# Two transformer layers: self-attention, cross-attention and mixture of experts

A Trainium2 kernel in raw Bass, and a series of changes to it. Each change is traced through the code, then its result is given.

Each trip of `Fori(0, TURNS)` takes two groups of four batches through two layers, one attention stage `n` per layer, group, attention kind and batch. The tensor engine runs a pipeline over the stages: `scores1` feeds `row_max` on the vector engine, `shift_rows` transposes the negated maxima, `shift_copy` appends them to the queries, and `scores2`, `exps` and `values` form the softmax sums. Expert work is cut into pieces that `pieces(n, g)` places in four slots per stage. The engines share eight PSUM banks: `MB` is bank 4 for transposes, `PB` is bank 5 for projections, and the scores take banks 0, 1, 6 and 7. Semaphores, most of which count per turn and many per stage, order the hand-overs between engines.

## The inputs

The reference program's inputs, by name, type and shape:

~~~text
x: float32 [16, 128, 128]
ctx_1024: float32 [16, 128, 128]
mask_BxSxS_ik0: int32 [16, 128, 128]
mask_BxSxS2_if1: int32 [16, 128, 128]
L0_xattn_sa_wq: float32 [128, 128]
L0_xattn_sa_bq: float32 [128]
L0_xattn_sa_wk: float32 [128, 128]
L0_xattn_sa_bk: float32 [128]
L0_xattn_sa_wv: float32 [128, 128]
L0_xattn_sa_bv: float32 [128]
L0_xattn_sa_wo: float32 [128, 128]
L0_xattn_sa_bo: float32 [128]
L0_xattn_ca_wq: float32 [128, 128]
L0_xattn_ca_bq: float32 [128]
L0_xattn_ca_wk: float32 [128, 128]
L0_xattn_ca_bk: float32 [128]
L0_xattn_ca_wv: float32 [128, 128]
L0_xattn_ca_bv: float32 [128]
L0_xattn_ca_wo: float32 [128, 128]
L0_xattn_ca_bo: float32 [128]
L0_xattn_r_w: float32 [128, 8]
L0_xattn_r_b: float32 [8]
L0_xattn_e_w1: float32 [8, 128, 512]
L0_xattn_e_b1: float32 [8, 512]
L0_xattn_e_w2: float32 [8, 512, 128]
L0_xattn_e_b2: float32 [8, 128]
L0_xattn_n1_g: float32 [128]
L0_xattn_n1_b: float32 [128]
L0_xattn_n2_g: float32 [128]
L0_xattn_n2_b: float32 [128]
L0_xattn_n3_g: float32 [128]
L0_xattn_n3_b: float32 [128]
L1_xattn_norm1_w: float32 [128]
L1_xattn_norm2_w: float32 [128]
L1_xattn_norm3_w: float32 [128]
L1_xattn_sa_wq: float32 [128, 128]
L1_xattn_sa_wk: float32 [128, 128]
L1_xattn_sa_wv: float32 [128, 128]
L1_xattn_sa_wo: float32 [128, 128]
L1_xattn_ca_wq: float32 [128, 128]
L1_xattn_ca_wk: float32 [128, 128]
L1_xattn_ca_wv: float32 [128, 128]
L1_xattn_ca_wo: float32 [128, 128]
L1_xattn_gate_w: float32 [8, 128]
L1_xattn_exp_w1: float32 [8, 512, 128]
L1_xattn_exp_w2: float32 [8, 128, 512]
L1_xattn_sh_w1: float32 [512, 128]
L1_xattn_sh_w2: float32 [128, 512]
~~~

## The kernel

This version passes the check below. Parts that the changes do not touch are left out, as marked.

~~~python
from contextlib import ExitStack
import concourse.bass as bass
from concourse import mybir
F32 = mybir.dt.float32
F32R = mybir.dt.float32r
BF16 = mybir.dt.bfloat16
I32 = mybir.dt.int32
ALU = mybir.AluOpType
ACT = mybir.ActivationFunctionType
AX = mybir.AxisListType
B, S, D = 16, 128, 128
H, HD = 16, 8
E0, E1, HID = 8, 9, 512
NE = 8
GB = 4
GROUPS = B // GB
T = GB * S
HC = HID // 128
HALF = H // 2
SR = 32
KR = HALF * HD + SR
LSTEPS = 2 * GB
PHASES = 4
STEPS = PHASES * LSTEPS
TURNS = GROUPS // 2
SLOTS = 4
L0_SLOTS = 11
SCALE = float(HD) ** -0.5
EPS = 1e-5
NEG = -65504.0
BIG = 1e30
ROWS = ["sa_bv", "ca_bv", "sa_bo", "ca_bo", "n1_g", "n1_b", "n2_g", "n2_b", "n3_g", "n3_b"]
COLS = ["n1_g", "n1_b", "n2_g", "n2_b", "norm1_w", "norm2_w", "norm3_w"]
class Signal:
    def __init__(self, sem, per):
        self.sem, self.per = sem, per
    def at(self, turn, k):
        return turn * self.per + k
def moe_first(m):
    return sum((E0, E1)[j // 2] for j in range(m))
def moe_pieces(l):
    n = (E0, E1)[l]
    out = [("h", 0, c) for c in range(HC)]
    for e in range(1, n):
        h, y = [("h", e, c) for c in range(HC)], [("y", e - 1, b) for b in range(GB)]
        if l == 0 and e == 2:
            out += [h[0], ("gt",), h[1], ("b2",), h[2], y[0], h[3], *y[1:]]
        else:
            out += [p for pair in zip(h, y) for p in pair]
    return out + [("y", n - 1, b) for b in range(GB)]
def moe_slots(m):
    first = SLOTS * (LSTEPS * (m + 1) + 1) + SLOTS - 1
    return first, (L0_SLOTS if m < 2 else SLOTS * (STEPS + 2) - first)
def moe_plan():
    plan = {}
# ... lines 56 to 63 left out
def two_layers(nc, x_tok, x_feat, ctx_feat, m_self, m_selfT, m_cross, m_crossT, att_w, w1_0, w2_0,
# ... lines 65 to 67 left out
    with ctx:
        def sb(name, shape, dt=F32):
            return ctx.enter_context(nc.sbuf_tensor(name, shape, dt))
        def sig(name, per):
            return Signal(ctx.enter_context(nc.semaphore(name)), per)
        WA = sb("WA", [128, 16, 128])
        W1 = [sb("W1a", [128, E0, HID]), sb("W1b", [128, E1, HID])]
        W2 = [sb("W2a", [128, E0, HC, D]), sb("W2b", [128, E1, HC, D])]
        GW = sb("GW", [128, 2, NE])
        RV = sb("RV", [128, len(ROWS) * D + NE])
        CV = sb("CV", [128, len(COLS)])
        CR = sb("CR", [128, 1])
        C64 = sb("C64", [64, 8])
        QB = sb("QB", [64, 4])
        B1 = sb("B1", [128, E0, HC])
        B2 = sb("B2", [NE, D])
        ID = sb("ID", [128, 128])
        IDB = sb("IDB", [128, 128], BF16)
        HM = sb("HM", [64, HALF])
        BEF = sb("BEF", [128, NE, NE])
        BS = sb("BS", [128, 2, D])
        EXPN = sb("EXPN", [128, 3])
        TICK = sb("TICK", [128, 3])
        Xin = sb("Xin", [128, GB, D])
        XFin = sb("XFin", [128, T])
        CF = [sb(f"CF{i}", [128, T]) for i in range(2)]
        X = [sb(f"X{i}", [128, GB, D]) for i in range(2)]
        XA = sb("XA", [128, T])
        XB = sb("XB", [128, T])
        XH = [sb(f"XH{i}", [128, T], F32R) for i in range(2)]
        XL = [sb(f"XL{i}", [128, T], F32R) for i in range(2)]
        XT = sb("XT", [128, 2, D])
        MI = sb("MI", [128, 2, GB, S], I32)
        MA = [sb(f"MA{i}", [128, 4, GB, S], BF16) for i in range(2)]
        MZ = sb("MZ", [128, 2, S])
        MF = sb("MF", [128, 2, GB, 4])
        K9 = sb("K9", [64, 2, 2, S])
        KX = [sb(f"KX{i}", [KR, H, S]) for i in range(3)]
        KB = sb("KB", [KR, H, S], BF16)
        Q9 = [sb(f"Q9{i}", [KR, 2, S]) for i in range(4)]
        QS = [sb(f"QS{i}", [KR, 2, S], BF16) for i in range(4)]
        VA = [sb(f"VA{i}", [128, H, HD + 1]) for i in range(4)]
        MX = sb("MX", [128, 2, H])
        NM = sb("NM", [128, 2, 2, SR])
        PT = sb("PT", [128, 2, 4, S])
        CA = sb("CA", [128, 2, H])
        CE = sb("CE", [128, 2, H])
        OT = sb("OT", [128, 2, 4, S])
        CW = sb("CW", [128, 2, H, HD + 1])
        OW = sb("OW", [128, H, HD + 1])
        RS = sb("RS", [128, 2, H])
        AN = sb("AN", [128, 2, D])
        AT = sb("AT", [128, 2, S])
        RR = sb("RR", [128, 2, D])
        BN = sb("BN", [128, 2, 6])
        MV = sb("MV", [128, 2, 2])
        SQ = sb("SQ", [128, D])
        SS = sb("SS", [128, 2])
        RE = sb("RE", [128, 2])
        RD = sb("RD", [128, 2])
        YN = sb("YN", [128, 2, D])
        YG = sb("YG", [128, D])
        JB = sb("JB", [128, GB, 6])
        JM = sb("JM", [128, GB, 2])
        JS = sb("JS", [128, GB])
        JE = sb("JE", [128, GB])
        JD = sb("JD", [128, 2, GB])
        JT = sb("JT", [128, GB, D])
        WH = sb("WH", [128, 2, HID], F32R)
        WL = sb("WL", [128, 2, HID], F32R)
        HT = sb("HT", [128, 2, HC, T])
        LG = sb("LG", [128, GB, NE])
        LM = sb("LM", [128, GB])
        LZ = sb("LZ", [128, GB, NE])
        LE = sb("LE", [128, GB, NE])
        GT = sb("GT", [128, GB, NE, NE])
        EQ = sb("EQ", [128, GB, NE, NE])
        RK = sb("RK", [128, GB, NE])
        GE = sb("GE", [128, GB, NE])
        GS = sb("GS", [128, GB])
        GR = sb("GR", [128, GB])
        G = sb("G", [128, GB, NE])
        GTT = JT[0:NE]
        bank = [ctx.enter_context(nc.psum_tensor(f"bank{i}", [128, 512], F32)) for i in range(8)]
        OB, TB, MB, PB = bank[2:6]
        PK, PV, PQ = PB[0:64, 0:256], PB[:, 256:384], PB[0:64, 0:256]
        S1_TWO, S2_TWO = LSTEPS + 2, LSTEPS + 1
        def s1_bank(n, g):
            return bank[(0, 7)[g % 2]] if n < S1_TWO else bank[0]
        def s2_bank(n, g):
            return bank[(1, 6)[g % 2]] if n < S2_TWO else bank[1]
        def h_bank(m, e, c):
            return bank[(6, 0, 1, 2)[c] if m == 3 else (6, 7)[c % 2] if e == 0 else 6]
        def y_bank(m, e):
            return bank[(7, 3)[e % 2]] if m == 3 else bank[7]
# ... lines 163 to 175 left out
        EX = moe_first(4)
        pk = sig("pk", N)
        pq = sig("pq", N)
        s1 = sig("s1", 4 * N)
        nmt = sig("nmt", N)
        s2 = sig("s2", 4 * N)
# ... lines 182 to 251 left out
        def row(name):
            i = ROWS.index(name)
            return RV[:, i * D:(i + 1) * D]
        def col(name):
            i = COLS.index(name)
            return CV[:, i:i + 1]
        def stage(n):
            ph, s = divmod(n, LSTEPS)
            return ph // 2, ph % 2, s // GB, s % GB
        def tok(t, b):
            return t[:, b * S:(b + 1) * S]
        def q_input(n):
            l, g, a, b = stage(n)
            return tok([[XFin, XB], [XA, XB]][l][a], b)
        def kv_input(n):
            l, g, a, b = stage(n)
            return tok(CF[g] if a else [XFin, XA][l], b)
        def hidden_done(m, k):
            return (hr, HC * E0 * (m % 2) + k) if m < 2 else (hs, HC * E1 * (m % 2) + k)
        plan = moe_plan()
        def pieces(n, g):
            return plan.get(SLOTS * n + g, ())
        def ends(n):
            return [m for m in range(2) if (sum(moe_slots(m)) - 1) // SLOTS == n]
# ... lines 276 to 279 left out
        def _(sp):
# ... lines 281 to 284 left out
            def x_load(g):
                sp.dma_start(Xin[:], x_tok[:, bass.ds(g * GB, GB), :]).then_inc(x_in.sem, 16)
            def xf_load(g):
                sp.dma_start(XFin[:], x_feat[:, bass.ds(g * T, T)]).then_inc(xf_in.sem, 16)
            def c_load(g, half):
                sp.dma_start(CF[half][:], ctx_feat[:, bass.ds(g * T, T)])\
                    .then_inc(c_in[half].sem, 16)
            def m_load(g, a):
                for i, m in enumerate(((m_self, m_selfT), (m_cross, m_crossT))[a]):
                    sp.dma_start(MI[:, i], m[:, bass.ds(g * GB, GB), :]).then_inc(m_in.sem, 16)
# ... lines 295 to 308 left out
            for l, (a, b) in enumerate(((w1_0, w2_0), (w1_1, w2_1))):
# ... lines 310 to 312 left out
                if l == 0:
                    c_load(1, 1)
            def turn(it, more):
                group = 2 * it
                sp.wait_ge(x0.sem, x0.at(it, 1))
# ... lines 318 to 344 left out
            with sp.Fori(0, TURNS - 1) as it:
                turn(it, True)
            turn(TURNS - 1, False)
            for g in range(2):
                sp.wait_ge(out_done[g].sem, out_done[g].at(TURNS, 16))
        N_CONST = 11
        @block.tensor
        def _(pe):
# ... lines 353 to 356 left out
            with pe.Fori(0, TURNS) as it:
                def w_of(n):
                    l, g, a, b = stage(n)
                    return (2 * l + a) * 4
                def proj_kv(n):
                    l, g, a, b = stage(n)
                    if l == 0 and a == 0 and b == 0:
                        pe.wait_ge(xf_in.sem, xf_in.at(it, 16 * (g + 1)))
                    if l == 0 and a == 1 and b == 0:
                        pe.wait_ge(c_in[g].sem, c_in[g].at(it, 16))
                    if l == 1 and a == 0 and b == 0:
                        pe.wait_ge(jxc.sem, jxc.at(it, g + 1))
                    if n:
                        pe.wait_ge(qs.sem, qs.at(it, n))
                    w = w_of(n)
                    for h in range(2):
                        pe.matmul(PK[:, h * S:(h + 1) * S], WA[:, w + 1, h * 64:h * 64 + 64],
                                  kv_input(n), start=True, stop=True)
                    pe.matmul(PV, kv_input(n), WA[:, w + 2, :], start=True, stop=True)\
                        .then_inc(pk.sem, 1)
                def proj_q(n):
                    l, g, a, b = stage(n)
                    pe.wait_ge(va.sem, va.at(it, n + 1))
                    if n - 2 >= N0:
                        pe.wait_ge(cw.sem, cw.at(it, n - 2 - N0 + 1))
                    if a == 1:
                        pe.wait_ge(xtc.sem, xtc.at(it, n - GB + 1))
                    w = w_of(n)
                    for h in range(2):
                        mm = pe.matmul(PQ[:, h * S:(h + 1) * S], WA[:, w, h * 64:h * 64 + 64],
                                       q_input(n), start=True, stop=True)
                    mm.then_inc(pq.sem, 1)
                def scores1(n, g):
                    l, gr_, a, b = stage(n)
                    if g == 0:
                        pe.wait_ge(kb.sem, kb.at(it, n + 1))
                        pe.wait_ge(qs.sem, qs.at(it, n + 1))
                        if n == 2 * LSTEPS or n == 3 * LSTEPS:
                            pe.wait_ge(ma.sem, ma.at(it, 2 * gr_ + 2))
                    q = 4 * n + g
                    free = q if n >= S1_TWO else q - 1
                    if free > 0:
                        pe.wait_ge(mx.sem, mx.at(it, free))
                    o = s1_bank(n, g)
                    if l:
                        pe.matmul(o[:], IDB[:],
                                  MA[gr_][:, 2 * a, b:b + 1, :].broadcast_to((128, 4, S)),
                                  start=True, stop=False, skip_group_check=True)
                    pe.matmul(o[:], QS[n % 4][:, g // 2, :], KB[:, 4 * g:4 * g + 4, :],
                              start=not l, stop=True, skip_group_check=True).then_inc(s1.sem, 1)
                def shift_rows(n):
                    pe.wait_ge(nm.sem, nm.at(it, n + 1))
                    if n == 1:
                        pe.wait_ge(nmc.sem, nmc.at(it, 1))
                    if n == 2:
                        pe.wait_ge(atc.sem, atc.at(it, 1))
                    if n >= 3:
                        pe.wait_ge(xtc.sem, xtc.at(it, n - 2))
                    for h in range(2):
                        mm = pe.transpose(MB[0:SR, h * S:(h + 1) * S], NM[:, n % 2, h, :], ID[:])
                    mm.then_inc(nmt.sem, 1)
                def scores2(n, g):
                    l, gr_, a, b = stage(n)
                    q = 4 * n + g
                    if g == 0:
                        pe.wait_ge(kx.sem, kx.at(it, n + 1))
                        pe.wait_ge(nmc.sem, nmc.at(it, n + 1))
                    free = q if n >= S2_TWO else q - 1
                    if free > 0:
                        pe.wait_ge(ex.sem, ex.at(it, free))
                    o = s2_bank(n, g)
                    if l:
                        pe.matmul(o[:], IDB[:],
                                  MA[gr_][:, 2 * a + 1, b:b + 1, :].broadcast_to((128, 4, S)),
                                  start=True, stop=False, skip_group_check=True)
                    for j in range(4):
                        mm = pe.matmul(o[:, j * S:(j + 1) * S], KX[n % 3][:, 4 * g + j, :],
                                       Q9[n % 4][:, g // 2, :], start=not l, stop=True,
                                       skip_group_check=True)
                    mm.then_inc(s2.sem, 1)
                def values(n, g):
                    pe.wait_ge(ex.sem, ex.at(it, 4 * n + g + 1))
                    if g == 0:
                        pe.wait_ge(va.sem, va.at(it, n + 1))
                        if n:
                            pe.wait_ge(otc.sem, otc.at(it, n))
                    for j in range(4):
                        mm = pe.matmul(OB[32 * j:32 * j + HD + 1, g * S:(g + 1) * S],
                                       VA[n % 4][:, 4 * g + j, :], PT[:, g % 2, j, :],
                                       start=True, stop=True, skip_group_check=True)
                    mm.then_inc(av.sem, 1)
                def masked_values(n):
                    l, g, a, b = stage(n)
                    pe.wait_ge(mz.sem, mz.at(it, n - N0 + 1))
                    pe.wait_ge(va.sem, va.at(it, min(n + 3, N)))
# ... lines 452 to 454 left out
                    pe.matmul(PB[:, 0:H * (HD + 1)], MZ[:, n % 2, :],
                              VA[n % 4][:].rearrange("p h d -> p (h d)"), start=True, stop=True)\
                        .then_inc(wz.sem, 1)
                def token_major(n):
# ... lines 459 to 471 left out
                def out_proj(n):
                    pe.wait_ge(atc.sem, atc.at(it, n + 1))
                    pe.matmul(TB[:, 0:128], AT[:, n % 2, :], WA[:, w_of(n) + 3, :],
                              start=True, stop=True).then_inc(zo.sem, 1)
                def feature_major(n):
                    pe.wait_ge(yn.sem, yn.at(it, n + 1))
                    if n + 1 < N:
                        pe.wait_ge(atc.sem, atc.at(it, n + 2))
                    else:
                        pe.wait_ge(xtc.sem, xtc.at(it, n))
                    pe.transpose(MB[:, 0:128], YN[:, n % 2, :], ID[:]).then_inc(xtt.sem, 1)
                def layer_input(m):
                    pe.wait_ge(jy.sem, jy.at(it, m + 1))
                    for b in range(GB):
                        mm = pe.transpose(bank[6][:, b * 128:(b + 1) * 128], JT[:, b, :], ID[:])
                    mm.then_inc(jxt.sem, 1)
                def logits(m):
                    l, g = divmod(m, 2)
                    pe.wait_ge(xl.sem, xl.at(it, (m + 1) * GB))
                    if m == 0:
                        pe.wait_ge(mx.sem, mx.at(it, 4 * S1_TWO))
                        pe.wait_ge(ex.sem, ex.at(it, 4 * S2_TWO))
                    else:
# ... lines 495 to 503 left out
                    if m == 3:
                        pe.wait_ge(mx.sem, mx.at(it, 4 * N))
                        pe.wait_ge(ex.sem, ex.at(it, 4 * N))
                        pe.wait_ge(otc.sem, otc.at(it, N))
# ... lines 508 to 524 left out
                def expert_out(m, e, b):
# ... lines 526 to 537 left out
                    for c in range(HC):
                        mm = pe.matmul(y_bank(m, e)[:, b * 128:(b + 1) * 128],
                                       HT[:, e % 2, c, b * 128:(b + 1) * 128],
                                       W2[l][:, e, c, :], start=(c == 0), stop=(c == HC - 1),
                                       skip_group_check=True)
                    if b == GB - 1:
                        mm.then_inc(yt.sem, 1)
                def gates_back(m):
                    pe.wait_ge(gg.sem, gg.at(it, m + 1))
                    pe.wait_ge(acc.sem, acc.at(it, moe_first(m) + 1))
                    for b in range(GB):
                        mm = pe.transpose(bank[7][0:NE, b * 128:(b + 1) * 128], G[:, b, :], ID[:])
                    mm.then_inc(gtt.sem, 1)
                def gates_b2(m):
                    pe.wait_ge(gtc.sem, gtc.at(it, m + 1))
                    for b in range(GB):
                        mm = pe.matmul(bank[7][:, b * 128:(b + 1) * 128], GTT[:, b, :], B2[:],
                                       start=True, stop=True)
                    mm.then_inc(b2t.sem, 1)
                def experts(ps):
                    for m, kind, *at in ps:
                        if kind == "lg":
                            logits(m)
                        elif kind == "h":
                            hidden(m, *at)
                        elif kind == "y":
                            expert_out(m, *at)
                        elif kind == "gt":
                            gates_back(m)
                        elif kind == "b2":
                            gates_b2(m)
                proj_kv(0)
                proj_q(0)
                proj_kv(1)
                proj_q(1)
                proj_kv(2)
                for g in range(4):
                    scores1(0, g)
                shift_rows(0)
                for n in range(N + 2):
                    on, more, last = n < N, n + 1 < N, 1 <= n <= N
                    if more:
                        scores1(n + 1, 0)
                    if on:
                        scores2(n, 0)
                    if last:
                        token_major(n - 1)
                    if more:
                        scores1(n + 1, 1)
                    experts(pieces(n, 0))
                    if on:
                        if n >= N0:
                            masked_values(n)
                        scores2(n, 1)
                        values(n, 0)
                    if last:
                        heads_back(n - 1)
                    if more:
                        scores1(n + 1, 2)
                    experts(pieces(n, 1))
                    if n >= 2:
                        feature_major(n - 2)
                    if last:
                        out_proj(n - 1)
                    if on:
                        scores2(n, 2)
                        values(n, 1)
                    if n + 2 < N:
                        proj_q(n + 2)
                    if more:
                        scores1(n + 1, 3)
                    experts(pieces(n, 2))
                    for m in ends(n - 1):
                        layer_input(m)
                    if on:
                        scores2(n, 3)
                        values(n, 2)
                    if n + 3 < N:
                        proj_kv(n + 3)
                    experts(pieces(n, 3))
                    if more:
                        shift_rows(n + 1)
                    if on:
                        values(n, 3)
                experts(alone)
                pe.wait_ge(acc.sem, acc.at(it, EX))
        @block.scalar
        def _(act):
            act.wait_ge(w_in.sem, 16 * N_CONST)
            act.wait_ge(c_zero.sem, 1)
            for a in range(2):
                for h in range(2):
                    act.activation(QB[:, 2 * a + h:2 * a + h + 1], C64[:, 4 * a + h:4 * a + h + 1],
                                   ACT.Copy, scale=SCALE).then_inc(c_qb.sem, 1)
            act.activation(CR[:], col("norm1_w"), ACT.Copy, scale=float(D) ** 0.5)\
                .then_inc(c_qb.sem, 1)
            act.wait_ge(c_qb.sem, 5)
            with act.Fori(0, TURNS) as it:
                def queries(n):
                    l, g, a, b = stage(n)
                    act.wait_ge(pq.sem, pq.at(it, n + 1))
                    if l == 0:
                        for h in range(2):
                            i = act.activation(Q9[n % 4][0:64, h, :], PQ[:, h * S:(h + 1) * S],
                                               ACT.Identity, scale=SCALE,
                                               bias=QB[:, 2 * a + h:2 * a + h + 1])
                    else:
                        i = act.activation(Q9[n % 4][0:64, :, :].rearrange("p h t -> p (h t)"), PQ,
                                           ACT.Copy, scale=SCALE)
                    i.then_inc(q9.sem, 1)
                    act.wait_ge(q9.sem, q9.at(it, n + 1))
                    act.activation(QS[n % 4][0:64, :, :], Q9[n % 4][0:64, :, :], ACT.Copy)\
                        .then_inc(qs.sem, 1)
                def exps(n, g):
                    act.wait_ge(s2.sem, s2.at(it, 4 * n + g + 1))
                    act.activation(PT[:, g % 2], s2_bank(n, g)[:], ACT.Exp).then_inc(ex.sem, 1)
                def shift_copy(n):
                    act.wait_ge(nmt.sem, nmt.at(it, n + 1))
                    act.activation(Q9[n % 4][64:96, :, :],
                                   MB[0:SR, 0:2 * S].rearrange("p (h t) -> p h t", h=2),
                                   ACT.Copy).then_inc(nmc.sem, 1)
                    if n >= N0:
                        act.wait_ge(ca.sem, ca.at(it, n - N0 + 1))
                        act.activation(CE[:, n % 2], CA[:, n % 2], ACT.Exp).then_inc(ce.sem, 1)
                def values_copy(n):
                    act.wait_ge(av.sem, av.at(it, 4 * n + 4))
                    act.activation(OT[:, n % 2].rearrange("p g t -> p (g t)"), OB[:],
                                   ACT.Copy).then_inc(otc.sem, 1)
                def heads_copy(n):
                    act.wait_ge(ant.sem, ant.at(it, n + 1))
                    act.activation(AT[:, n % 2, :], MB[:, 0:128], ACT.Copy).then_inc(atc.sem, 1)
                def norm_scale(n):
                    l, g, a, b = stage(n)
                    name = [["n1", "n2"], ["norm2", "norm3"]][l][a]
                    act.wait_ge(xtt.sem, xtt.at(it, n + 1))
# ... lines 673 to 679 left out
                def split_weights(x):
                    m = max(j for j in range(4) if moe_first(j) <= x)
                    if x == moe_first(m) and m in (0, 2):
                        act.wait_ge(moe_w[m // 2].sem, 16 * 2 * (E0, E1)[m // 2])
                    if x >= 2:
                        act.wait_ge(ht.sem, ht.at(it, HC * (x - 1)))
                    act.activation(WH[:, x % 2], W1[m // 2][:, x - moe_first(m)], ACT.Copy)\
                        .then_inc(wh.sem, 1)
                def experts(ps):
                    for m, kind, *at in ps:
                        if kind == "le":
                            act.wait_ge(lz.sem, lz.at(it, m + 1))
                            act.activation(LE[:], LZ[:], ACT.Exp).then_inc(le.sem, 1)
                        elif kind == "gt":
                            act.wait_ge(gtt.sem, gtt.at(it, m + 1))
                            act.activation(GTT[:].rearrange("p b t -> p (b t)"), bank[7][0:NE, :],
                                           ACT.Copy).then_inc(gtc.sem, 1)
                        elif kind == "h":
                            e, c = at
                            act.wait_ge(ht.sem, ht.at(it, HC * (moe_first(m) + e) + c + 1))
                            if m < 2:
                                act.activation(HT[:, e % 2, c, :], h_bank(m, e, c)[:], ACT.Relu,
                                               bias=B1[:, e, c:c + 1]).then_inc(hr.sem, 1)
                            else:
                                act.activation(HT[:, e % 2, c, :], h_bank(m, e, c)[:], ACT.Tanh,
                                               scale=0.5).then_inc(th.sem, 1)
                            if c == 0 and moe_first(m) + e + 1 < EX:
                                split_weights(moe_first(m) + e + 1)
# ... lines 708 to 710 left out
                for n in range(N + 2):
                    if n == GB:
                        split_weights(0)
                    on, more, last = n < N, n + 1 < N, 1 <= n <= N
                    if last:
                        values_copy(n - 1)
                    if on:
                        exps(n, 0)
                    experts(pieces(n, 0))
                    if last:
                        heads_copy(n - 1)
                    if on:
                        exps(n, 1)
                    experts(pieces(n, 1))
                    if n >= 2:
                        norm_scale(n - 2)
                    if on:
                        exps(n, 2)
                    experts(pieces(n, 2))
                    for m in ends(n - 1):
                        act.wait_ge(jxt.sem, jxt.at(it, m + 1))
                        act.activation(XA[:], bank[6][:], ACT.Copy, scale=CR[:])\
                            .then_inc(jxc.sem, 1)
                    if n + 2 < N:
                        queries(n + 2)
                    if on:
                        exps(n, 3)
                    experts(pieces(n, 3))
                    if more:
                        shift_copy(n + 1)
                experts(alone)
        @block.vector
        def _(dve):
            dve.memset(NM[:], 0.0)
            dve.memset(OB[:], 0.0)
            for t in Q9:
                dve.memset(t[64:96], 0.0)
            for t in VA:
                dve.memset(t[:, :, HD:HD + 1], 1.0)
            for t in QS:
                i = dve.memset(t[64:96], 0.0)
            i.then_inc(c_zero.sem, 1)
            dve.wait_ge(kx_ones.sem, 16 * 3)
            dve.tensor_copy(KB[64:96], KX[0][64:96]).then_inc(kb_ones.sem, 1)
            dve.wait_ge(w_in.sem, 16 * N_CONST)
            dve.tensor_tensor(BS[:, 0], row("n1_b"), row("ca_bo"), ALU.add).then_inc(c_bs.sem, 1)
            dve.tensor_copy(BS[:, 1], row("n2_b")).then_inc(c_bs.sem, 1)
            with dve.Fori(0, TURNS) as it:
                def keys_values(n):
                    l, g, a, b = stage(n)
                    dve.wait_ge(pk.sem, pk.at(it, n + 1))
                    if n >= 2:
                        dve.wait_ge(kx.sem, kx.at(it, n - 1))
                    if l == 0:
                        for h in range(2):
                            i = dve.tensor_scalar(K9[:, n % 2, h, :], PK[:, h * S:(h + 1) * S],
                                                  C64[:, 4 * a + 2 + h:4 * a + 3 + h], None, ALU.add)
                    else:
                        i = dve.tensor_copy(K9[:, n % 2].rearrange("p h t -> p (h t)"), PK)
                    i.then_inc(k9.sem, 1)
                    v = PV.rearrange("p (h d) -> p h d", h=H)
                    if l == 0:
                        i = dve.tensor_tensor(VA[n % 4][:, :, 0:HD], v,
                                              row(("sa_bv", "ca_bv")[a]).rearrange(
                                                  "p (h d) -> p h d", h=H), ALU.add)
                    else:
                        i = dve.tensor_copy(VA[n % 4][:, :, 0:HD], v)
                    i.then_inc(va.sem, 1)
                def keys_bf16(n):
                    dve.wait_ge(kx.sem, kx.at(it, n + 1))
                    dve.tensor_copy(KB[0:64], KX[n % 3][0:64]).then_inc(kb.sem, 1)
                def row_max(n, g):
                    dve.wait_ge(s1.sem, s1.at(it, 4 * n + g + 1))
                    dve.tensor_reduce(MX[:, n % 2, 4 * g:4 * g + 4],
                                      s1_bank(n, g)[:].rearrange("p (j k) -> p j k", j=4),
                                      AX.X, ALU.max).then_inc(mx.sem, 1)
                def shift(n):
                    l, g, a, b = stage(n)
                    dve.wait_ge(mx.sem, mx.at(it, 4 * n + 4))
                    src = MX[:, n % 2].rearrange("p (a h) -> p a h", a=2)
                    dst = NM[:, n % 2, :, 0:HALF]
                    if l == 0:
                        dve.tensor_scalar(dst, src, -1.0, None, ALU.mult).then_inc(nm.sem, 1)
                    else:
                        dve.tensor_scalar(dst, src, MF[:, a, b, 3:4], -1.0, ALU.max, ALU.mult)\
                            .then_inc(nm.sem, 1)
                        dve.wait_ge(nm.sem, nm.at(it, n + 1))
                        dve.tensor_scalar(CA[:, n % 2].rearrange("p (a h) -> p a h", a=2), dst,
                                          NEG, 0.0, ALU.add, ALU.min).then_inc(ca.sem, 1)
                def mask_ones(n):
                    l, g, a, b = stage(n)
                    dve.tensor_scalar(MZ[:, n % 2], MA[g][:, 2 * a + 1, b], 0.0, None, ALU.is_lt)\
                        .then_inc(mz.sem, 1)
                def masked_sum(n):
                    m = n - N0
                    dve.wait_ge(wz.sem, wz.at(it, m + 1))
                    dve.wait_ge(ce.sem, ce.at(it, m + 1))
                    c = CE[:, n % 2].rearrange("p (h o) -> p h o", o=1)\
                        .broadcast_to((128, H, HD + 1))
                    dve.tensor_tensor(CW[:, n % 2],
                                      PB[:, 0:H * (HD + 1)].rearrange("p (h d) -> p h d", h=H),
                                      c, ALU.mult).then_inc(cw.sem, 1)
                def normalise(n):
                    dve.wait_ge(ott.sem, ott.at(it, n + 1))
                    o = TB[:].rearrange("p (h r) -> p h r", h=H)
                    if n >= N0:
                        m = n - N0
                        dve.wait_ge(cw.sem, cw.at(it, m + 1))
                        dve.tensor_tensor(OW[:], o[:, :, 0:HD + 1], CW[:, n % 2], ALU.add)\
                            .then_inc(ow.sem, 1)
                        dve.wait_ge(ow.sem, ow.at(it, m + 1))
# ... lines 822 to 824 left out
                    dve.wait_ge(rs.sem, rs.at(it, n + 1))
                    r = RS[:, n % 2].rearrange("p (h o) -> p h o", o=1).broadcast_to((128, H, HD))
                    dve.tensor_tensor(AN[:, n % 2].rearrange("p (h d) -> p h d", h=H),
                                      o[:, :, 0:HD], r, ALU.mult).then_inc(an.sem, 1)
                def residual(n):
                    l, g, a, b = stage(n)
                    dve.wait_ge(zo.sem, zo.at(it, n + 1))
                    if l == 0:
# ... lines 833 to 836 left out
                        slot = n % 2
                        dve.tensor_tensor(RR[:, slot], TB[:, 0:128], X[g][:, b], ALU.add)\
                            .then_inc(rr.sem, 1)
                        dve.wait_ge(rr.sem, rr.at(it, n + 1))
                        dve.bn_stats(BN[:, slot], RR[:, slot]).then_inc(bns.sem, 1)
                        dve.wait_ge(bns.sem, bns.at(it, n + 1))
                        dve.tensor_copy(TICK[:, 1:2], BN[:, slot, 0:1])
                        dve.bn_aggr(MV[:, slot], BN[:, slot]).then_inc(mv.sem, 1)
                    else:
                        dve.tensor_tensor(X[g][:, b], TB[:, 0:128], X[g][:, b], ALU.add)\
                            .then_inc(rr.sem, 1)
                        dve.wait_ge(rr.sem, rr.at(it, n + 1))
# ... lines 849 to 851 left out
                def norm_out(n):
                    l, g, a, b = stage(n)
                    dve.wait_ge(rd.sem, rd.at(it, n + 1))
                    if n >= 2:
# ... lines 856 to 877 left out
                def per_batch(t):
                    return t.rearrange("p (b o) -> p b o", o=1).broadcast_to((128, GB, D))
# ... lines 880 to 889 left out
                def junction_norm(m):
# ... lines 891 to 896 left out
                    for step, (dst, a, b, op) in enumerate((
# ... lines 898 to 902 left out
                        dve.wait_ge(jt.sem, jt.at(it, 4 * m + step + 2))
                    dve.tensor_reduce(JS[:], JT[:], AX.X, ALU.add).then_inc(js.sem, 1)
                def junction_rms(m):
                    dve.wait_ge(jd.sem, jd.at(it, 2 * m + 2))
                    dve.wait_ge(js.sem, js.at(it, m + 1))
                    dve.tensor_tensor(JT[:], X[m][:], per_batch(JD[:, 1]), ALU.mult)\
                        .then_inc(jy.sem, 1)
                def rank(m):
# ... lines 911 to 918 left out
                    dve.wait_ge(lg.sem, lg.at(it, m + 1))
                    dve.tensor_reduce(LM[:], LG[:], AX.X, ALU.max).then_inc(lm.sem, 1)
                    shape = (128, GB, NE, NE)
                    other = LG[:].rearrange("p b (o j) -> p b o j", o=1).broadcast_to(shape)
# ... lines 923 to 934 left out
                    dve.wait_ge(lgr.sem, lgr.at(it, 4 * m + 2))
                    dve.tensor_tensor(GT[:], GT[:], EQ[:], ALU.add).then_inc(lgr.sem, 1)
                    dve.wait_ge(lgr.sem, lgr.at(it, 4 * m + 3))
                    dve.tensor_reduce(RK[:], GT[:], AX.X, ALU.add).then_inc(lgr.sem, 1)
                def gates(m):
                    dve.wait_ge(lgr.sem, lgr.at(it, 4 * m + 4))
# ... lines 941 to 943 left out
                    dve.wait_ge(ge.sem, ge.at(it, m + 1))
                    dve.tensor_reduce(GS[:], GE[:], AX.X, ALU.add).then_inc(gs.sem, 1)
                    dve.wait_ge(gs.sem, gs.at(it, m + 1))
                    dve.reciprocal(GR[:], GS[:]).then_inc(gr.sem, 1)
# ... lines 948 to 951 left out
                def add_expert(m, e):
# ... lines 953 to 961 left out
                    if e == NE:
                        dve.scalar_tensor_tensor(X[g][:].rearrange("p b d -> p (b d)"), y[:], 0.5,
                                                 X[g][:].rearrange("p b d -> p (b d)"), ALU.mult,
                                                 ALU.add).then_inc(acc.sem, 1)
                        return
                    for b in range(GB):
# ... lines 968 to 970 left out
                    i.then_inc(acc.sem, 1)
                def experts(ps):
                    for m, kind, *at in ps:
                        if kind == "lg":
                            rank(m)
                        elif kind == "le":
                            gates(m)
                        elif kind == "h" and m >= 2:
                            e, c = at
                            k = HC * (E1 * (m % 2) + e) + c + 1
                            dve.wait_ge(th.sem, th.at(it, k))
                            dve.scalar_tensor_tensor(HT[:, e % 2, c, :], HT[:, e % 2, c, :], 1.0,
                                                     h_bank(m, e, c)[:], ALU.add, ALU.mult)\
                                .then_inc(hs.sem, 1)
                        elif kind == "y" and at[1] == GB - 1:
                            add_expert(m, at[0])
                        elif kind == "b2":
                            dve.wait_ge(b2t.sem, b2t.at(it, m + 1))
                            dve.wait_ge(acc.sem, acc.at(it, moe_first(m) + 1))
                            x = X[m][:].rearrange("p b d -> p (b d)")
                            dve.tensor_tensor(x, bank[7][:], x, ALU.add).then_inc(xb2.sem, 1)
                            dve.wait_ge(xb2.sem, xb2.at(it, m + 1))
                keys_values(0)
# ... lines 994 to 1041 left out
        def _(pool):
# ... lines 1043 to 1047 left out
            with pool.Fori(0, TURNS) as it:
# ... lines 1049 to 1068 left out
                def junction_root(src, eps, m, k):
                    pool.tensor_tensor(JE[:], src, EXPN[:, eps:eps + 1].broadcast_to((128, GB)),
                                       ALU.add).then_inc(je.sem, 1)
                    pool.wait_ge(je.sem, je.at(it, 2 * m + k + 1))
                    pool.tensor_tensor(JD[:, k], JE[:], EXPN[:, 0:1].broadcast_to((128, GB)),
                                       ALU.pow).then_inc(jd.sem, 1)
                def affine(n):
                    l, g, a, b = stage(n)
                    pool.wait_ge(yn.sem, yn.at(it, n + 1))
                    pool.tensor_tensor(YG[:], YN[:, n % 2], row(("n1_g", "n2_g")[a]), ALU.mult)\
                        .then_inc(yg.sem, 1)
                    pool.wait_ge(yg.sem, yg.at(it, n + 1))
                    pool.tensor_tensor(X[g][:, b], YG[:], BS[:, a], ALU.add).then_inc(xg.sem, 1)
                def low_input(n):
                    l, g, a, b = stage(n)
                    pool.wait_ge(xtc.sem, xtc.at(it, n + 1))
                    pool.tensor_tensor(tok(XL[g], b), XT[:, n % 2], tok(XH[g], b).bitcast(F32),
                                       ALU.subtract).then_inc(xl.sem, 1)
                def low_weights(x):
                    m = max(j for j in range(4) if moe_first(j) <= x)
                    pool.wait_ge(wh.sem, wh.at(it, x + 1))
                    pool.tensor_tensor(WL[:, x % 2], W1[m // 2][:, x - moe_first(m)],
                                       WH[:, x % 2].bitcast(F32), ALU.subtract)\
                        .then_inc(wl.sem, 1)
                def experts(ps):
                    for m, kind, *at in ps:
                        x = moe_first(m) + at[0] + 1 if kind == "h" and at[1] == 0 else EX
                        if x < EX:
                            low_weights(x)
                def group_masks(g, a):
                    pool.wait_ge(m_in.sem, m_in.at(it, 32 * (2 * g + a + 1)))
                    pool.tensor_tensor(TICK[:, 0:1], EXPN[:, 0:1], EXPN[:, 0:1], ALU.mult)
                    pool.tensor_scalar(MA[g][:, 2 * a:2 * a + 2].rearrange("p m b t -> p (m b t)"),
                                       MI[:].rearrange("p m b t -> p (m b t)"), 0.0, -BIG,
                                       ALU.is_equal, ALU.mult).then_inc(ma.sem, 1)
                bo = row("sa_bo").rearrange("p (o d) -> p o d", o=1).broadcast_to((128, GB, D))
                def layer0_input(g):
                    pool.wait_ge(x_in.sem, x_in.at(it, 16 * (g + 1)))
                    pool.wait_ge(out_done[g].sem, out_done[g].at(it, 16))
                    pool.tensor_tensor(X[g][:], Xin[:], bo, ALU.add).then_inc(x0.sem, 1)
                spread(0)
                spread(1)
# ... lines 1111 to 1145 left out
def kernel(**inputs):
# ... lines 1147 to 1191 left out
    for name, v in arrays.items():
        v = c(v)
        feed[name] = v
        args.append(nc.dram_tensor(name, v.shape, mybir.dt.from_np(v.dtype),
                                   kind="ExternalInput").ap())
    out = nc.dram_tensor("out", (S, B, D), F32, kind="ExternalOutput").ap()
# ... lines 1198 to 1201 left out
~~~

## The check

Each version is built for the chip and then run in the instruction-level simulator with its race detector on. The run must end, and the outputs must be finite and agree with the reference within bounds. A version can fail by a data race (a PSUM bank conflict among them), a semaphore race, a deadlock, NaN or inf, wrong values, a read of memory that it has not written, or a refusal by the build. The simulator fills memory that was never written with NaN and refuses most reads of bytes that still belong to an earlier tile.

## Change 1, to the kernel above

~~~diff
--- before.py
+++ after.py
@@ -597,10 +597,11 @@
                     experts(pieces(n, 1))
                     if n >= 2:
                         feature_major(n - 2)
+                    if on:
+                        scores2(n, 2)
                     if last:
                         out_proj(n - 1)
                     if on:
-                        scores2(n, 2)
                         values(n, 1)
                     if n + 2 < N:
                         proj_q(n + 2)
@@ -617,6 +618,8 @@
                     experts(pieces(n, 3))
                     if more:
                         shift_rows(n + 1)
+                    if n + 3 < N:
+                        proj_kv(n + 3)
                     if on:
                         values(n, 3)
                 experts(alone)
~~~

The change issues `scores2(n, 2)` before `out_proj(n - 1)` and adds a call of `proj_kv(n + 3)` after `shift_rows(n + 1)`, keeping the earlier call. Two things are to be checked: whether `pk` rises exactly once per stage, as the count in `keys_values` assumes, and whether every write of `PK` and `PV` into `PB` is ordered against the reads of that bank by other engines.

Before the stage loop, `proj_kv(0)` to `proj_kv(2)` raise `pk` to 3. In trip n = 0 the earlier call of `proj_kv(n + 3)` raises it to 4 and the added call to 5. `keys_values(3)` waits `pk.at(it, n + 1)`, which is 4, so the first call alone releases it. `pk` no longer counts stages.

`PK` and `PV` lie in `PB`, which is `bank[5]`. The second `proj_kv(3)` writes both again. Its only wait is `qs` at 3, already met for the first call. `shift_rows(1)` between them waits for `nm` at 2 and `nmc` at 1, and neither `shift(1)` nor the copy of stage 0 waits for stage 3's projection. The count that shows stage 3's reads done, `va` at 4, is first awaited by `proj_q(3)` in trip n = 1.

So the vector engine's reads in `keys_values(3)` and the second write are unordered. The Trainium skill's page "PSUM — Partial Sum Buffer" forbids two engines on one bank and quadrant at once, even though the rewritten values are equal. This is a data race on bank 5.

Verdict: it fails with a data race.

Result: the version failed with a data race.

~~~text
PsumBankConflict: PSUM bank conflict (core 0): DVE READ(bank5) and the earlier PE WRITE(bank5) both use PSUM bank 5, partitions 0-31, and nothing orders them: the earlier instruction is PE instruction #60 and engine DVE is only synchronized with PE instructions through #56. Two engines may not access one 2048-byte PSUM bank within the same 32-partition quadrant at the same time, reads included and whether or not their bytes overlap (here partitions 0-63 on PE and 0-63 on DVE): the bank is one single-ported RAM per partition and the hardware does not arbitrate. On trn2 the NEFF runs to completion and NRT reports TRAINIUM_NC_ERROR_TYPE_PSUM_COLLISION (NRT_EXEC_COMPLETED_WITH_ERR, code 1004), a colliding read can return corrupted data and a colliding Activation or DVE write is mostly dropped; measured for every pairing of a PE write, an Activation read or write and a DVE read or write in one block, clean across quadrants and across banks. Order the two with a semaphore wait, or put them on different banks. (neuron-cc's scheduler fences such pairs, in a pass concourse does not run; Tile serializes the accesses to each PSUM bank.)
[cut]
~~~

## Change 2, to the kernel above

~~~diff
--- before.py
+++ after.py
@@ -24,7 +24,7 @@
 STEPS = PHASES * LSTEPS
 TURNS = GROUPS // 2
 SLOTS = 4
-L0_SLOTS = 11
+L0_SLOTS = 10
 SCALE = float(HD) ** -0.5
 EPS = 1e-5
 NEG = -65504.0
@@ -87,7 +87,7 @@
         BEF = sb("BEF", [128, NE, NE])
         BS = sb("BS", [128, 2, D])
         EXPN = sb("EXPN", [128, 3])
-        TICK = sb("TICK", [128, 3])
+        TICK = sb("TICK", [128, 4])
         Xin = sb("Xin", [128, GB, D])
         XFin = sb("XFin", [128, T])
         CF = [sb(f"CF{i}", [128, T]) for i in range(2)]
@@ -108,6 +108,7 @@
         QS = [sb(f"QS{i}", [KR, 2, S], BF16) for i in range(4)]
         VA = [sb(f"VA{i}", [128, H, HD + 1]) for i in range(4)]
         MX = sb("MX", [128, 2, H])
+        SM = sb("SM", [128, 4, S], BF16)
         NM = sb("NM", [128, 2, 2, SR])
         PT = sb("PT", [128, 2, 4, S])
         CA = sb("CA", [128, 2, H])
@@ -398,12 +399,8 @@
                     if free > 0:
                         pe.wait_ge(mx.sem, mx.at(it, free))
                     o = s1_bank(n, g)
-                    if l:
-                        pe.matmul(o[:], IDB[:],
-                                  MA[gr_][:, 2 * a, b:b + 1, :].broadcast_to((128, 4, S)),
-                                  start=True, stop=False, skip_group_check=True)
                     pe.matmul(o[:], QS[n % 4][:, g // 2, :], KB[:, 4 * g:4 * g + 4, :],
-                              start=not l, stop=True, skip_group_check=True).then_inc(s1.sem, 1)
+                              start=True, stop=True).then_inc(s1.sem, 1)
                 def shift_rows(n):
                     pe.wait_ge(nm.sem, nm.at(it, n + 1))
                     if n == 1:
@@ -612,11 +609,11 @@
                     if on:
                         scores2(n, 3)
                         values(n, 2)
+                    if more:
+                        shift_rows(n + 1)
                     if n + 3 < N:
                         proj_kv(n + 3)
                     experts(pieces(n, 3))
-                    if more:
-                        shift_rows(n + 1)
                     if on:
                         values(n, 3)
                 experts(alone)
@@ -735,9 +732,9 @@
                         queries(n + 2)
                     if on:
                         exps(n, 3)
-                    experts(pieces(n, 3))
                     if more:
                         shift_copy(n + 1)
+                    experts(pieces(n, 3))
                 experts(alone)
         @block.vector
         def _(dve):
~~~

The change drops the mask matmul from `scores1`, sets `L0_SLOTS` to 10, moves `shift_rows` and `shift_copy` ahead of `pieces(n, 3)`, and allocates `SM`. Two things are to be checked: whether `shift` gets from `MX` a value that suits every layer 1 row, fully masked ones included, and whether all engines' waits can be met under the new plan and order.

`scores1` now leaves raw scores in its bank, and `row_max` reduces them without a mask, so `MX` holds a raw maximum r of ordinary size. In layer 1, `shift` writes minus the larger of `MX` and `MF[:, a, b, 3:4]`, a value no greater than -r. `CA` is that value plus `NEG`, so no greater than -r - 65504, and `CE`, its exponential, is 0 in fp32 for every row. `CW` is then 0.

Take a row whose 128 mask entries are all zero, the case that `mask_ones` and `masked_sum` serve. `scores2` still adds -1e30 at every key, so `PT` is 0 for that row. The ones column of `VA` sums these to 0, and `OW` adds the zero `CW`. `RS` is the factor by which `AN` normalises this sum, and the reciprocal of 0 is infinite.

`moe_slots(0)` becomes (39, 10), and `ends` still finds 48 // 4 = 12 and 80 // 4 = 20. The moved calls keep one `nmt` and one `nmc` increment per stage, and `SM` is unused. No call order restores the masked maximum, so `RS` becomes nonfinite.

Verdict: it produces NaN or inf.

Result: the version produced NaN or inf.

~~~text
NonfiniteError: RS has 16384 nonfinite elements, 100%
~~~

## Change 3, to the kernel above

~~~diff
--- before.py
+++ after.py
@@ -597,6 +597,8 @@
                     experts(pieces(n, 1))
                     if n >= 2:
                         feature_major(n - 2)
+                    if on:
+                        scores2(n, 2)
                     if last:
                         out_proj(n - 1)
                     if on:
@@ -612,11 +614,11 @@
                     if on:
                         scores2(n, 3)
                         values(n, 2)
-                    if n + 3 < N:
-                        proj_kv(n + 3)
                     experts(pieces(n, 3))
                     if more:
                         shift_rows(n + 1)
+                    if n + 3 < N:
+                        proj_kv(n + 3)
                     if on:
                         values(n, 3)
                 experts(alone)
~~~

The change adds a `scores2(n, 2)` call before `out_proj(n - 1)`, keeps the later one, and moves `proj_kv(n + 3)` behind `shift_rows(n + 1)`. Two things are to be checked: whether the vector engine can serve `pieces(n, 3)` and `shift(n + 1)` before `keys_values(n + 3)` needs `pk`, and whether `s2` rises exactly once per `(n, g)`, as `exps` counts it.

Three projections before the loop bring `pk` to 3, and the moved `proj_kv(3)` stands at the tail of trip n = 0, behind `pieces(0, 3)` and `shift_rows(1)`. Both `scores2(0, 2)` calls stand ahead of that tail on the tensor queue, so whatever the tail awaits, the pair is met first.

`scores2(0, 0)` and `scores2(0, 1)` bring `s2` to 2, the added `scores2(0, 2)` to 3 and the kept one to 4. `exps(0, 2)` waits for 3, so the added call releases it. It reads `s2_bank(0, 2)`, `bank[1]`, which the kept call writes again. That call has q = 2, and with n below `S2_TWO` = 9 its `free` is 1, so it waits for `ex` at 1, met before the added call. The read in `exps(0, 2)` is finished only at `ex` 3.

The Trainium skill's page "PSUM — Partial Sum Buffer" makes such a write and read of one bank a collision. The surplus count also releases `exps(0, 3)` before `scores2(0, 3)`, but that stands later on the activation queue. The race is on bank 1.

Verdict: it fails with a data race.

Result: the version failed with a data race.

~~~text
PsumBankConflict: PSUM bank conflict (core 0): Activation READ(bank1) and the earlier PE WRITE(bank1) both use PSUM bank 1, partitions 0-31, and nothing orders them: the earlier instruction is PE instruction #42 and engine Activation is only synchronized with PE instructions through #38. Two engines may not access one 2048-byte PSUM bank within the same 32-partition quadrant at the same time, reads included and whether or not their bytes overlap (here partitions 0-127 on PE and 0-127 on Activation): the bank is one single-ported RAM per partition and the hardware does not arbitrate. On trn2 the NEFF runs to completion and NRT reports TRAINIUM_NC_ERROR_TYPE_PSUM_COLLISION (NRT_EXEC_COMPLETED_WITH_ERR, code 1004), a colliding read can return corrupted data and a colliding Activation or DVE write is mostly dropped; measured for every pairing of a PE write, an Activation read or write and a DVE read or write in one block, clean across quadrants and across banks. Order the two with a semaphore wait, or put them on different banks. (neuron-cc's scheduler fences such pairs, in a pass concourse does not run; Tile serializes the accesses to each PSUM bank.)
[cut]
~~~
